# Window-score softmax read straight from PSUM, G evacuation split by bank, and tensor-engine order in the attention steps revised

A Trainium2 kernel in raw Bass, reviewed for correctness before it was run.

## The reference

~~~python
import numpy as np
import jax
import jax.numpy as jnp
def _softmax(x, axis=-1):
    return jax.nn.softmax(x, axis=axis)
def _gelu(x):
    return jax.nn.gelu(x, approximate=True)
def _silu(x):
    return jax.nn.silu(x)
def _sigmoid(x):
    return jax.nn.sigmoid(x)
def _layernorm(x, axis=-1, eps=1e-05):
    m = jnp.mean(x, axis=axis, keepdims=True)
    v = jnp.var(x, axis=axis, keepdims=True)
    return (x - m) / jnp.sqrt(v + eps)
def _scatter_add(tgt, idx, src, axis=0):
    return tgt.at[idx].add(src)
def _segment_sum(src, seg, n):
    return jax.ops.segment_sum(src, seg, n)
kernel_name = 'mk_audio_tower_d1_tok_audfeat256_r4_1d9ae4'
def setup_inputs(seed: int=0):
    np.random.seed(seed)
    _w = jnp.asarray
    def _rec_inputs():
        import jax
        import jax.numpy as jnp
        _rk = jax.random.key(seed)
        x = -7.10856e-05 + 0.999911 * jax.random.normal(jax.random.fold_in(_rk, 1), (64, 64, 375), jnp.float32)
        return x
    x = _rec_inputs()
    def _L0_tok_setup():
        import jax, jax.numpy as jnp
        import numpy as np
        KERNEL_SIZE = 8
        key = jax.random.key(seed)
        k1, k2 = jax.random.split(key)
        B, F, T = (16, 64, 4096)
        x = jax.random.normal(k1, (B, F, T), dtype=jnp.float32)
        w = jax.random.normal(k2, (1, F), dtype=jnp.float32) * 0.05
        b = jnp.zeros((1,), dtype=jnp.float32)
        return {'x': x, 'w': w, 'b': b}
    _L0_tok_all = _L0_tok_setup()
    _L0_tok_in = {k: v for k, v in _L0_tok_all.items() if k in ('w', 'b')}
    del _L0_tok_all
    def _L0_attn_setup():
        import jax, jax.numpy as jnp
        import numpy as np
        from math import sqrt
        DIM = 64
        key = jax.random.key(seed)
        k1, k2, k3, k4 = jax.random.split(key, 4)
        B, T, D, H, R = (2, 1024, DIM, 8, 32)
        def xavier(k, shape, fan_in, fan_out):
            a = sqrt(6.0 / (fan_in + fan_out))
            return jax.random.uniform(k, shape, jnp.float32, -a, a)
        x = jax.random.normal(k1, (B, T, D), jnp.float32)
        Q = xavier(k2, (H, R, D), D, R)
        K = xavier(k3, (H, R, D), D, R)
        VO = xavier(k4, (H, D, D), D, D)
        return {'x': x, 'Q': Q, 'K': K, 'VO': VO}
    _L0_attn_all = _L0_attn_setup()
    _L0_attn_in = {k: v for k, v in _L0_attn_all.items() if k in ('Q', 'K', 'VO')}
    del _L0_attn_all
    def _L0_ffn_setup():
        import jax, jax.numpy as jnp
        import numpy as np
        C = 64
        HID = 256
        E = 8
        TEMP = 1.0
        key = jax.random.key(seed)
        ks = jax.random.split(key, 7)
        x = jax.random.normal(ks[0], (8, 4096, C), dtype=jnp.float32)
        W1 = jax.random.normal(ks[1], (C, HID), dtype=jnp.float32) * 0.02
        b1 = jnp.zeros((HID,), dtype=jnp.float32)
        Wg = jax.random.normal(ks[2], (HID, E), dtype=jnp.float32) * 0.02
        bg = jnp.zeros((E,), dtype=jnp.float32)
        Wd = jax.random.normal(ks[3], (E, HID, C), dtype=jnp.float32) * 0.02
        bd = jnp.zeros((E, C), dtype=jnp.float32)
        return {'x': x, 'W1': W1, 'b1': b1, 'Wg': Wg, 'bg': bg, 'Wd': Wd, 'bd': bd}
    _L0_ffn_all = _L0_ffn_setup()
    _L0_ffn_in = {k: v for k, v in _L0_ffn_all.items() if k in ('W1', 'b1', 'Wg', 'bg', 'Wd', 'bd')}
    del _L0_ffn_all
    return {'x': x, 'L0_tok_w': _L0_tok_in['w'], 'L0_tok_b': _L0_tok_in['b'], 'L0_attn_Q': _L0_attn_in['Q'], 'L0_attn_K': _L0_attn_in['K'], 'L0_attn_VO': _L0_attn_in['VO'], 'L0_ffn_W1': _L0_ffn_in['W1'], 'L0_ffn_b1': _L0_ffn_in['b1'], 'L0_ffn_Wg': _L0_ffn_in['Wg'], 'L0_ffn_bg': _L0_ffn_in['bg'], 'L0_ffn_Wd': _L0_ffn_in['Wd'], 'L0_ffn_bd': _L0_ffn_in['bd']}
def reference(x, L0_tok_w, L0_tok_b, L0_attn_Q, L0_attn_K, L0_attn_VO, L0_ffn_W1, L0_ffn_b1, L0_ffn_Wg, L0_ffn_bg, L0_ffn_Wd, L0_ffn_bd):
    import jax
    import jax.numpy as jnp
    def _L0_tok_ref(x, w, b):
        import jax, jax.numpy as jnp
        import numpy as np
        KERNEL_SIZE = 8
        k = KERNEL_SIZE
        B, F, T = x.shape
        pad = -T % k
        if pad:
            x = jnp.pad(x, ((0, 0), (0, 0), (0, pad)))
            T += pad
        nw = T // k
        xp = x.reshape(B, F, nw, k).transpose(0, 2, 3, 1)
        scores = jnp.einsum('bwkf,of->bwko', xp, w) + b
        weights = jax.nn.softmax(scores, axis=2)
        pooled = jnp.sum(xp * weights, axis=2)
        return pooled
    def _L0_attn_ref(x, Q, K, VO):
        import jax, jax.numpy as jnp
        import numpy as np
        from math import sqrt
        DIM = 64
        d = x.shape[-1]
        q = jnp.einsum('btd,hrd->bhtr', x, Q)
        k = jnp.einsum('bud,hrd->bhur', x, K)
        scores = jnp.einsum('bhtr,bhur->bhtu', q, k) / sqrt(d)
        attn = jax.nn.softmax(scores, axis=-1)
        ctx = jnp.einsum('bhtu,bud->bhtd', attn, x)
        out = jnp.einsum('bhtd,hde->bte', ctx, VO)
        return out
    def _L0_ffn_ref(x, W1, b1, Wg, bg, Wd, bd):
        import jax, jax.numpy as jnp
        import numpy as np
        C = 64
        HID = 256
        E = 8
        TEMP = 1.0
        orig_shape = x.shape
        xf = x.reshape(-1, orig_shape[-1])
        H = jax.nn.gelu(xf @ W1 + b1, approximate=False)
        probs = jax.nn.softmax((H @ Wg + bg) / TEMP, axis=-1)
        assign = jnp.argmax(probs, axis=-1)
        out = jnp.zeros_like(xf)
        for e in range(Wd.shape[0]):
            y = H @ Wd[e] + bd[e]
            sel = (assign == e)[:, None]
            out = out + jnp.where(sel, probs[:, e:e + 1] * y, 0.0)
        return out.reshape(orig_shape)
    h = _L0_tok_ref(x, L0_tok_w, L0_tok_b)
    h = h + _L0_attn_ref(_layernorm(h, axis=-1), L0_attn_Q, L0_attn_K, L0_attn_VO)
    h = h + _L0_ffn_ref(_layernorm(h, axis=-1), L0_ffn_W1, L0_ffn_b1, L0_ffn_Wg, L0_ffn_bg, L0_ffn_Wd, L0_ffn_bd)
    return h
_drawn_inputs = setup_inputs
def setup_inputs(seed=0):
    import zlib
    import numpy as np
    out = dict(_drawn_inputs(seed))
    spreads = {'L0_ffn_b1': (0.0, 0.8), 'L0_ffn_bg': (0.0, 0.365), 'L0_ffn_bd': (0.0, 0.519)}
    factors = {'L0_ffn_W1': 8.0, 'L0_ffn_Wg': 8.0, 'L0_ffn_Wd': 8.0}
    for name, (base, spread) in spreads.items():
        noise = np.random.default_rng([zlib.crc32(name.encode()), seed]).standard_normal(out[name].shape)
        drawn = base * np.exp(spread * noise) if base else spread * noise
        out[name] = jnp.asarray(drawn.astype(out[name].dtype))
    for name, factor in factors.items():
        out[name] = (out[name] * factor).astype(out[name].dtype)
    return out
~~~

## The kernel before

This version passed the check below.

~~~python
from contextlib import ExitStack
import concourse.bass as bass
from concourse import mybir
F32 = mybir.dt.float32
BF16 = mybir.dt.bfloat16
ALU = mybir.AluOpType
ACT = mybir.ActivationFunctionType
AX = mybir.AxisListType
def audio_tower_kernel(nc, x, tok_w, tok_b, Q, K, VO, W1, b1, Wg, bg, Wd, bd, out):
    B, F, T_RAW = x.shape
    WIN = 8
    NW = -(-T_RAW // WIN)
    T = NW * WIN
    H, R, _ = Q.shape
    HID = W1.shape[1]
    E = Wg.shape[1]
    NPAIR = B // 2
    P = 128
    TP = 64
    NQ = 4
    QP = NPAIR // NQ
    NR = QP // 2
    HC = H // 2
    LNW = QP * NW
    NSTEP = NPAIR // 2
    G4 = 4 * NW
    QS = NSTEP // NQ
    NF = 8
    FT = 8 * NW
    HCH = HID // P
    STARTS = [0, P, FT - P]
    SKIP = 2 * P - (FT - P)
    EC = E * F
    EPS = 1e-5
    with ExitStack() as ctx:
        def sb(name, shape, dt=F32):
            return ctx.enter_context(nc.sbuf_tensor(name, shape, dt))
        def ps(name, shape):
            return ctx.enter_context(nc.psum_tensor(name, shape, F32))
        def sem(name):
            return ctx.enter_context(nc.semaphore(name))
        x_sb = sb("x_sb", [P, NPAIR, T])
        wcol = sb("wcol", [P, 1])
        eps = sb("eps", [P, 1])
        tokb = sb("tokb", [P, 1])
        wscore = sb("wscore", [P, QP * (96 + 2)])
        sel = sb("sel", [96, QP, P], BF16)
        sc = sb("sc", [96, NQ, T])
        ident = sb("ident", [P, P])
        mean64 = sb("mean64", [P, P])
        ones3 = sb("ones3", [96, P], BF16)
        wmax = sb("wmax", [96, NW])
        wmaxb = sb("wmaxb", [96, NW])
        wexp = sb("wexp", [96, T])
        wsum = sb("wsum", [96, NW])
        wrec = sb("wrec", [96, NW])
        wprob = sb("wprob", [96, T])
        wrest = sb("wrest", [96, T])
        wmid = sb("wmid", [96, T], BF16)
        wpieces = sb("wpieces", [96, T], BF16)
        wbc = sb("wbc", [P, 2, 2, T])
        prod = sb("prod", [P, 2, 2, T])
        hT = sb("hT", [P, NPAIR, NW])
        xnT = sb("xnT", [P, NPAIR, NW])
        cen = sb("cen", [P, LNW])
        sq = sb("sq", [P, LNW])
        lnv = sb("lnv", [P, LNW])
        rstd = sb("rstd", [P, LNW])
        q_sb = sb("q_sb", [R, H, F])
        k_sb = sb("k_sb", [R, H, F])
        MM = sb("MM", [F, HC, P])
        VOg = sb("VOg", [P, 4, F])
        XT = [sb(f"XT{s}", [P, 4, P]) for s in range(2)]
        XB = [sb(f"XB{s}", [P, 4, P]) for s in range(2)]
        G = [sb(f"G{s}", [P, HC, G4]) for s in range(2)]
        rmax = sb("rmax", [P, 16])
        D = sb("D", [P, 16, NW])
        Ex = sb("Ex", [P, 16, NW])
        rsum = sb("rsum", [P, 16])
        rrec = [sb(f"rrec{s}", [P, 16]) for s in range(2)]
        Pn = [sb(f"Pn{s}", [P, 16, TP]) for s in range(2)]
        PT = sb("PT", [P, 4, G4])
        C = sb("C", [P, 4, 4, NW])
        w1_sb = sb("w1_sb", [F, HID])
        b1_sb = sb("b1_sb", [P, HCH])
        wg_sb = sb("wg_sb", [P, HCH, E])
        bg_sb = sb("bg_sb", [P, E])
        wd_sb = sb("wd_sb", [P, HCH, E, F])
        bdrow = sb("bdrow", [96, EC])
        bdrest = sb("bdrest", [96, EC])
        bdmid = sb("bdmid", [96, EC], BF16)
        bd3 = sb("bd3", [96, EC], BF16)
        rank = sb("rank", [P, E])
        xq = [sb(f"xq{s}", [P, FT]) for s in range(2)]
        Hs = [sb(f"Hs{s}", [P, HCH, FT]) for s in range(2)]
        lg = sb("lg", [P, 3, E])
        lmax = sb("lmax", [P, 3])
        ld = sb("ld", [P, 3, E])
        le = sb("le", [P, 3, E])
        lsum = sb("lsum", [P, 3])
        lrec = sb("lrec", [P, 3])
        lscore = sb("lscore", [P, 3, E])
        lbest = sb("lbest", [P, 3])
        lmask = sb("lmask", [P, 3, E])
        gate = sb("gate", [P, 3, E])
        z = sb("z", [P, 2, E, F])
        ysel = sb("ysel", [P, 3, F])
        osb = [sb(f"osb{s}", [P, 3, F]) for s in range(2)]
        bank = ps("bank", [P, 8, 512])
        psScore = [bank[0:96, i, 0:T] for i in range(NQ)]
        psMM = bank[0:F, 4, :]
        psW = bank[:, 6:8, 0:T]
        psLN = bank[:, 7, 0:LNW]
        psG = bank[:, 0:2, :]
        psT = bank[:, 0:2, :]
        psS = bank[:, 2:4, :]
        psO = bank[:, 2, 0:2 * NW]
        psC = bank[:, 4:6, :]
        psH = [bank[:, i, 0:FT] for i in (0, 1)]
        psL = [bank[:, i, 0:3 * E] for i in (2, 3)]
        psR = [bank[:, i, 64:64 + 3 * F] for i in (2, 3)]
        psY = [bank[:, i, :] for i in (4, 5, 6)]
        NX = 8
        s_x = [sem(f"s_x{i}") for i in range(NX)]
        s_wload = sem("s_wload")
        s_aload = sem("s_aload")
        s_fload = sem("s_fload")
        s_bdload = sem("s_bdload")
        ALOADS = 16 * (2 + 4)
        s_zero = sem("s_zero")
        s_vz = sem("s_vz")
        s_pz = sem("s_pz")
        s_sel = sem("s_sel")
        s_idt = sem("s_idt")
        s_wsc = sem("s_wsc")
        s_rank = sem("s_rank")
        s_score = sem("s_score")
        s_wmax, s_wmaxb, s_wsub, s_wexp, s_wsum, s_wrec, s_wprob = [
            sem(n) for n in ("s_wmax", "s_wmaxb", "s_wsub", "s_wexp", "s_wsum", "s_wrec", "s_wprob")]
        s_wpc = sem("s_wpc")
        s_wbc = sem("s_wbc")
        s_sc = sem("s_sc")
        s_wcp = sem("s_wcp")
        s_prod = sem("s_prod")
        s_prodp = sem("s_prodp")
        s_pool = sem("s_pool")
        s_mm = sem("s_mm")
        s_mmc = sem("s_mmc")
        s_mean = sem("s_mean")
        s_cen = sem("s_cen")
        s_sq = sem("s_sq")
        s_var = sem("s_var")
        s_ln = sem("s_ln")
        s_rstd = sem("s_rstd")
        s_xn = sem("s_xn")
        s_xt = [sem(f"s_xt{i}") for i in range(2)]
        s_g = sem("s_g")
        s_gev = sem("s_gev")
        s_s = sem("s_s")
        s_xtr = sem("s_xtr")
        s_xb = sem("s_xb")
        s_max = sem("s_max")
        s_sub = sem("s_sub")
        s_exp = sem("s_exp")
        s_sum = sem("s_sum")
        s_rec = sem("s_rec")
        s_pn = sem("s_pn")
        s_t = sem("s_t")
        s_pt = sem("s_pt")
        s_c = sem("s_c")
        s_cev = sem("s_cev")
        s_o = sem("s_o")
        s_res = sem("s_res")
        s_bd = sem("s_bd")
        s_xq = [sem(f"s_xq{i}") for i in range(2)]
        s_h = sem("s_h")
        s_gelu = sem("s_gelu")
        s_lg = sem("s_lg")
        s_y = sem("s_y")
        s_lgb, s_lmax, s_lsub, s_gexp, s_lsum, s_lrec, s_lscore, s_lbest, s_lmask, s_gate = [
            sem(n) for n in ("s_lgb", "s_lmax", "s_lsub", "s_gexp", "s_lsum", "s_lrec", "s_lscore", "s_lbest",
                             "s_lmask", "s_gate")]
        s_z = sem("s_z")
        s_ys = sem("s_ys")
        s_fin = sem("s_fin")
        s_out = [sem(f"s_out{i}") for i in range(2)]
        def after(eng, s, v):
            if not isinstance(v, int) or v > 0:
                eng.wait_ge(s, v)
        def steps(eng, first, last, lo, hi, body):
            for k in range(first, lo):
                body(k, k % 2, k // 2)
            if hi > lo:
                assert (hi + 1 - lo) % 2 == 0
                with eng.Fori(0, (hi + 1 - lo) // 2) as i:
                    for s in range(lo, lo + 2):
                        body(i * 2 + s, s % 2, i + s // 2)
            for k in range(max(hi, lo - 1) + 1, last + 1):
                body(k, k % 2, k // 2)
        def attention_steps(eng, step):
            step(-2, 0, 1, 1)
            step(-1, 1, 1, 2)
            step(0, 0, 1, 3)
            with eng.Fori(2, NQ) as q:
                for j in range(QS):
                    step(q * QS + (j + 1 - 2 * QS), (j + 1) % 2, q, j)
            for k in range(2 * QS + 1, NSTEP + 1):
                step(k, k % 2, *{9: (0, 4), 10: (1, 4), 13: (2, 4)}.get(k, (None, None)))
        def runs(k, n=NSTEP):
            return not isinstance(k, int) or 0 <= k < n
        def at(k, n):
            return slice(k, k + n) if isinstance(k, int) else bass.ds(k, n)
        block = ctx.enter_context(nc.Block())
        @block.sync
        def _(sp):
            xv = x.rearrange("(p b) f t -> (b f) p t", b=2)
            per = NPAIR // NX
            for b2 in range(2):
                sp.dma_start(wcol[b2 * F:b2 * F + F, :], tok_w.rearrange("o f -> f o")).then_inc(s_wload, 16)
            for i in range(NX):
                sp.dma_start(x_sb[:, i * per:(i + 1) * per, 0:T_RAW], xv[:, i * per:(i + 1) * per, :]).then_inc(s_x[i], 16)
            def load_xt(k, s, _):
                after(sp, s_xtr, k - 1)
                dst = XT[s][:, :, :].rearrange("p (r b) c -> p r b c", b=2)
                for b2 in range(2):
                    for par in range(2):
                        sp.dma_start(dst[par * TP:par * TP + F, :, b2, par * TP:par * TP + NW],
                                     xnT[b2 * F:b2 * F + F, at(k * 2, 2), :]).then_inc(s_xt[s], 16)
            sp.wait_ge(s_zero, 1)
            sp.wait_ge(s_xn, 1)
            for k in range(QS):
                load_xt(k, k % 2, 0)
            with sp.Fori(1, NQ) as q:
                sp.wait_ge(s_xn, q + 1)
                for j in range(QS):
                    load_xt(q * QS + j, j % 2, 0)
            def load_xq(k, s, h):
                sp.wait_ge(s_xn, h + (NQ + 1))
                after(sp, s_lg, k - 1)
                for half, src in enumerate((xnT, hT)):
                    dst = xq[s][half * F:half * F + F, :].rearrange("p (r b t) -> p r b t", b=2, t=NW)
                    for b2 in range(2):
                        sp.dma_start(dst[:, :, b2, :], src[b2 * F:b2 * F + F, at(k * 4, 4), :]).then_inc(s_xq[s], 16)
            steps(sp, 0, NF - 1, 2, NF - 1, load_xq)
        @block.gpsimd
        def _(pool):
            pool.memset(ident[:, :], 0.0).then_inc(s_pz, 1)
            pool.memset(sel[:, :, :], 0.0).then_inc(s_pz, 1)
            pool.wait_ge(s_pz, 2)
            pool.affine_select(out=ident[:, :], in_=ident[:, :], compare_op=ALU.not_equal, fill=1.0,
                               base=0, pattern=[[-1, P]], channel_multiplier=1).then_inc(s_idt, 1)
            for j in range(3):
                pool.wait_ge(s_idt if j == 0 else s_sel, max(j, 1))
                v = sel[32 * j:32 * j + 32, :, :].rearrange("q i (b f) -> q i b f", b=2)
                pool.affine_select(out=v, in_=v, compare_op=ALU.not_equal, fill=1.0, base=0,
                                   pattern=[[-2, QP], [-1, 2], [0, F]], channel_multiplier=1).then_inc(s_sel, 1)
            pool.wait_ge(s_sel, 3)
            for s in range(2):
                pool.memset(Pn[s][:, :, :], 0.0).then_inc(s_pz, 1)
            pool.wait_ge(s_pz, 4)
            for e in range(E):
                pool.memset(rank[:, e:e + 1], float(E - e)).then_inc(s_rank, 1)
            def round_products(n, s, direct=0):
                pool.wait_ge(s_wcp, n + 1)
                after(pool, s_pool, n - 1)
                pool.tensor_tensor(prod[:, s, direct:2, :], x_sb[:, at(n * 2 + direct, 2 - direct), :],
                                   wbc[:, s, direct:2, :], ALU.mult).then_inc(s_prodp, 1)
            def normalise(k, s):
                pool.wait_ge(s_rec, k + 1)
                after(pool, s_t, k - 1)
                pool.tensor_tensor(Pn[s][:, :, 0:NW], Ex[:, :, :],
                                   rrec[s][:, :].unsqueeze(2).to_broadcast([P, 16, NW]),
                                   ALU.mult).then_inc(s_pn, 1)
            def step(k, s, q=None, slot=None):
                if slot in (1, 2):
                    round_products(q * NR + 2 * (slot - 1), 0)
                if runs(k + 1):
                    normalise(k + 1, 1 - s)
                if slot in (1, 2):
                    round_products(q * NR + 2 * (slot - 1) + 1, 1)
            for n in range(NR):
                round_products(n, n % 2, direct=1)
            attention_steps(pool, step)
            def store(k, s, _):
                pool.wait_ge(s_fin, k + 1)
                o = out.rearrange("b t c -> (b t) c")[at(k * FT, FT), :]
                pool.dma_start(o[0:2 * P, :].rearrange("(j p) c -> p j c", p=P), osb[s][:, 0:2, :]).then_inc(s_out[s], 16)
                pool.dma_start(o[2 * P:FT, :], osb[s][SKIP:P, 2, :]).then_inc(s_out[s], 16)
            steps(pool, 0, NF - 1, 0, NF - 1, store)
            for s in range(2):
                pool.wait_ge(s_out[s], 32 * (NF // 2))
        @block.scalar
        def _(act):
            act.preload_act_table_set("natural_log_exp_and_others")
            act.dma_start(tokb[:, :], tok_b.rearrange("(o a) -> o a", a=1).to_broadcast([P, 1])).then_inc(s_wload, 16)
            act.dma_start(q_sb[:, :, :], Q.rearrange("h r d -> r h d")).then_inc(s_aload, 16)
            act.dma_start(k_sb[:, :, :], K.rearrange("h r d -> r h d")).then_inc(s_aload, 16)
            vov = VO.rearrange("(cc c2 par) d e -> c2 d cc par e", c2=2, par=2)
            for c2 in range(2):
                for cc in range(2):
                    act.dma_start(VOg[c2 * F:c2 * F + F, 2 * cc:2 * cc + 2, :], vov[c2, :, cc]).then_inc(s_aload, 16)
            act.dma_start(w1_sb[:, :], W1).then_inc(s_fload, 16)
            act.dma_start(b1_sb[:, :], b1.rearrange("(c p) -> p c", p=P), allow_slow_non_contiguous=True).then_inc(s_fload, 16)
            act.dma_start(wg_sb[:, :, :], Wg.rearrange("(c p) e -> p c e", p=P)).then_inc(s_fload, 16)
            act.dma_start(bg_sb[:, :], bg.rearrange("(o e) -> o e", o=1).to_broadcast([P, E])).then_inc(s_fload, 16)
            for c in range(HCH):
                act.dma_start(wd_sb[:, c, :, :], Wd[:, c * P:(c + 1) * P, :].rearrange("e p c -> p e c")).then_inc(s_fload, 16)
            act.wait_ge(s_vz, 4)
            for j in range(3):
                act.dma_start(bdrow[32 * j:32 * j + 1, :], bd.rearrange("(o e) c -> o (e c)", o=1)).then_inc(s_bdload, 16)
            def copy_scores(q):
                act.wait_ge(s_score, q + 1)
                nc.scalar.copy(sc[:, q, :], psScore[q]).then_inc(s_sc, 1)
            def window_exp(q):
                act.wait_ge(s_wsub, q + 1)
                nc.scalar.activation(wexp[:, :], wexp[:, :], ACT.Exp).then_inc(s_wexp, 1)
            def copy_weights(n, s, direct=0):
                act.wait_ge(s_wbc, n + 1)
                after(act, s_prodp, n - 1)
                nc.scalar.copy(wbc[:, s, direct:2, :], psW[:, direct:2, :]).then_inc(s_wcp, 1)
            def square(n):
                act.wait_ge(s_cen, n + 1)
                nc.scalar.activation(sq[:, :], cen[:, :], ACT.Square).then_inc(s_sq, 1)
            def inverse_root(n):
                act.wait_ge(s_var, n + 1)
                nc.scalar.activation(lnv[:, :], psLN, ACT.Ln, bias=eps[:, 0:1]).then_inc(s_ln, 1)
                act.wait_ge(s_ln, n + 1)
                nc.scalar.activation(rstd[:, :], lnv[:, :], ACT.Exp, scale=-0.5).then_inc(s_rstd, 1)
            def evac_g(k, s):
                act.wait_ge(s_g, k + 1)
                after(act, s_s, k - 1)
                nc.scalar.copy(G[s][:, :, :].rearrange("p (a c) n -> p a (c n)", a=2), psG[:, :, 0:2 * G4]).then_inc(s_gev, 1)
            def exp(k):
                act.wait_ge(s_sub, k + 1)
                after(act, s_pn, k)
                nc.scalar.activation(Ex[:, :, :], D[:, :, :], ACT.Exp, scale=float(F) ** -0.5).then_inc(s_exp, 1)
            def evac_t(k):
                act.wait_ge(s_t, k + 1)
                after(act, s_c, k)
                nc.scalar.copy(PT[:, :, :].rearrange("p b (g t) -> p (b g) t", t=NW),
                               psT.rearrange("p k (g t) -> p (k g) t", t=TP)[:, :, 0:NW]).then_inc(s_pt, 1)
            def evac_c(k):
                act.wait_ge(s_c, k + 1)
                after(act, s_o, k)
                nc.scalar.copy(C[:, :, :, :].rearrange("p (k b) g t -> p k b (g t)", k=2),
                               psC[:, :, 0:2 * G4].rearrange("p k (b n) -> p k b n", b=2)).then_inc(s_cev, 1)
            def step(k, s, q=None, slot=None):
                ln = q + NQ if slot == 4 else q
                if runs(k - 1):
                    evac_c(k - 1)
                if runs(k + 2):
                    evac_g(k + 2, s)
                if runs(k + 1):
                    exp(k + 1)
                if slot == 1 or slot == 2:
                    copy_weights(q * NR + 2 * (slot - 1), 0)
                if slot == 3 or slot == 4:
                    square(ln)
                if runs(k):
                    evac_t(k)
                if slot == 0:
                    window_exp(q)
                if slot == 1 or slot == 2:
                    copy_weights(q * NR + 2 * (slot - 1) + 1, 1)
                if slot == 3 or slot == 4:
                    inverse_root(ln)
            copy_scores(0)
            window_exp(0)
            act.wait_ge(s_mm, 1)
            nc.scalar.copy(MM[:, :, :].rearrange("d c e -> d (c e)"), psMM).then_inc(s_mmc, 1)
            copy_scores(1)
            for n in range(NR):
                copy_weights(n, n % 2, direct=1)
            square(0)
            inverse_root(0)
            copy_scores(2)
            copy_scores(3)
            window_exp(1)
            attention_steps(act, step)
            square(2 * NQ - 1)
            inverse_root(2 * NQ - 1)
            def gelu(k, s):
                act.wait_ge(s_h, k + 1)
                after(act, s_y, 3 * (k - 1))
                for c in range(HCH):
                    nc.scalar.activation(Hs[s][:, c, :], psH[c], ACT.Gelu, bias=b1_sb[:, c:c + 1]).then_inc(s_gelu, 1)
            def gate_exp(k):
                act.wait_ge(s_lsub, k + 1)
                nc.scalar.activation(le[:, :, :], ld[:, :, :], ACT.Exp).then_inc(s_gexp, 1)
            act.wait_ge(s_fload, 16 * 6)
            gelu(0, 0)
            def fstep(k, s, _):
                if runs(k + 1, NF):
                    gelu(k + 1, 1 - s)
                gate_exp(k)
            steps(act, 0, NF - 1, 1, NF - 2, fstep)
        @block.vector
        def _(dve):
            def link(ins, s, n):
                ins.then_inc(s, 1)
                dve.wait_ge(s, n)
            def split3(src, rest, mid, pieces, s, n):
                link(nc.vector.tensor_copy(pieces, src), s, n + 1)
                link(nc.vector.tensor_tensor(rest, src, pieces, ALU.subtract), s, n + 2)
                link(nc.vector.tensor_copy(mid, rest), s, n + 3)
                link(nc.vector.tensor_copy(pieces[32:64], mid[32:64]), s, n + 4)
                link(nc.vector.tensor_tensor(pieces[64:96], rest[64:96], mid[64:96], ALU.subtract), s, n + 5)
            nc.vector.memset(wscore[:, :], 0.0).then_inc(s_wsc, 1)
            nc.vector.memset(x_sb[:, :, T_RAW:T], 0.0).then_inc(s_wsc, 1)
            nc.vector.memset(eps[:, :], EPS).then_inc(s_wsc, 1)
            dve.wait_ge(s_wsc, 3)
            dve.wait_ge(s_wload, 48)
            for b2 in range(2):
                dst = wscore[b2 * F:b2 * F + F, :].rearrange("p (i c) -> p i c", c=98)[:, :, b2:b2 + 65:32]
                nc.vector.tensor_copy(dst, wcol[b2 * F:b2 * F + F, :].unsqueeze(2).to_broadcast([F, QP, 3])).then_inc(s_wsc, 1)
            for v in (XT[0][:, :, :], XT[1][:, :, :]):
                nc.vector.memset(v, 0.0).then_inc(s_vz, 1)
            nc.vector.memset(bdrow[:, :], 0.0).then_inc(s_vz, 1)
            nc.vector.memset(mean64[:, :], 0.0).then_inc(s_vz, 1)
            dve.wait_ge(s_vz, 4)
            for b2 in range(2):
                nc.vector.memset(mean64[b2 * F:b2 * F + F, b2 * F:b2 * F + F], 1.0 / F).then_inc(s_vz, 1)
            dve.wait_ge(s_vz, 6)
            nc.vector.memset(ones3[:, :], 1.0).then_inc(s_zero, 1)
            win = "p (w k) -> p w k"
            def window_softmax(q):
                n = q + 1
                dve.wait_ge(s_sc, n)
                sq_ = sc[:, at(q, 1), :].rearrange("p o (w k) -> p (o w) k", k=WIN)
                link(nc.vector.tensor_reduce(wmax[:, :], sq_, AX.X, ALU.max), s_wmax, n)
                link(nc.vector.tensor_scalar(wmaxb[:, :], wmax[:, :], tokb[0:96, 0:1], None, ALU.add), s_wmaxb, n)
                nc.vector.scalar_tensor_tensor(
                    out=wexp[:, :].rearrange(win, k=WIN), in0=sq_, scalar=tokb[0:96, 0:1],
                    in1=wmaxb[:, :].unsqueeze(2).to_broadcast([96, NW, WIN]), op0=ALU.add,
                    op1=ALU.subtract).then_inc(s_wsub, 1)
                dve.wait_ge(s_wexp, n)
                ex = wexp[:, :].rearrange(win, k=WIN)
                link(nc.vector.tensor_reduce(wsum[:, :], ex, AX.X, ALU.add), s_wsum, n)
                link(nc.vector.reciprocal(wrec[:, :], wsum[:, :]), s_wrec, n)
                link(nc.vector.tensor_tensor(wprob[:, :].rearrange(win, k=WIN), ex,
                                             wrec[:, :].unsqueeze(2).to_broadcast([96, NW, WIN]), ALU.mult), s_wprob, n)
                after(dve, s_wbc, q * NR)
                split3(wprob[:, :], wrest[:, :], wmid[:, :], wpieces[:, :], s_wpc, q * 5)
            def direct_product(n, s):
                dve.wait_ge(s_wbc, n + 1)
                after(dve, s_pool, n - 1)
                nc.vector.tensor_tensor(prod[:, s, 0, :], x_sb[:, 2 * n, :], psW[:, 0, :], ALU.mult).then_inc(s_prod, 1)
            def pool_round(n, s):
                if isinstance(n, int) and n < NR:
                    dve.wait_ge(s_prod, n + 1)
                dve.wait_ge(s_prodp, n + 1)
                nc.vector.tensor_reduce(hT[:, at(n * 2, 2), :], prod[:, s, :, :].rearrange("p j (w k) -> p j w k", k=WIN),
                                        AX.X, ALU.add).then_inc(s_pool, 1)
            def quarter(t, q):
                return t[:, at(q * QP, QP), :].rearrange("p r t -> p (r t)")
            def centre(n, q):
                dve.wait_ge(s_mean, n + 1)
                nc.vector.tensor_tensor(cen[:, :], quarter(hT, q), psLN, ALU.subtract).then_inc(s_cen, 1)
            def scale(n, q):
                dve.wait_ge(s_rstd, n + 1)
                nc.vector.tensor_tensor(quarter(xnT, q), cen[:, :], rstd[:, :], ALU.mult).then_inc(s_xn, 1)
            sS = psS[:, :, 0:2 * G4].rearrange("p k (g u) -> p k g u", u=NW)
            def max_sub(k):
                dve.wait_ge(s_xtr, k + 1)
                link(nc.vector.tensor_reduce(rmax[:, :].rearrange("p (k g) -> p k g", k=2), sS, AX.X, ALU.max), s_max, k + 1)
                after(dve, s_exp, k)
                nc.vector.tensor_tensor(D[:, :, :].rearrange("p (k g) u -> p k g u", k=2), sS,
                                        rmax[:, :].rearrange("p (k g) -> p k g", k=2).unsqueeze(3).to_broadcast([P, 2, 8, NW]),
                                        ALU.subtract).then_inc(s_sub, 1)
            def evac_xb(k, s):
                after(dve, s_c, k - 1)
                nc.vector.tensor_copy(XB[s][:, 0:2, :], psS[:, :, 384:512]).then_inc(s_xb, 1)
                nc.vector.tensor_copy(XB[s][:, 2:4, :], psC[:, :, 384:512]).then_inc(s_xb, 1)
            def row_sum(k, s):
                dve.wait_ge(s_exp, k + 1)
                link(nc.vector.tensor_reduce(rsum[:, :], Ex[:, :, :], AX.X, ALU.add), s_sum, k + 1)
                after(dve, s_pn, k - 1)
                nc.vector.reciprocal(rrec[s][:, :], rsum[:, :]).then_inc(s_rec, 1)
            def residual(k):
                dve.wait_ge(s_o, k + 1)
                h = hT[:, at(k * 2, 2), :].rearrange("p r t -> p (r t)")
                nc.vector.tensor_tensor(h, h, psO, ALU.add).then_inc(s_res, 1)
            def step(k, s, q=None, slot=None):
                ln = q + NQ if slot == 4 else q
                if runs(k + 1):
                    max_sub(k + 1)
                    evac_xb(k + 1, 1 - s)
                if slot == 3 or slot == 4:
                    centre(ln, q)
                if runs(k + 1):
                    row_sum(k + 1, 1 - s)
                if runs(k - 1):
                    residual(k - 1)
                if slot == 1 or slot == 2:
                    pool_round(q * NR + 2 * (slot - 1), 0)
                if slot == 0:
                    window_softmax(q)
                if slot == 1 or slot == 2:
                    pool_round(q * NR + 2 * (slot - 1) + 1, 1)
                if slot == 3 or slot == 4:
                    scale(ln, q)
            window_softmax(0)
            direct_product(0, 0)
            direct_product(1, 1)
            pool_round(0, 0)
            direct_product(2, 0)
            pool_round(1, 1)
            direct_product(3, 1)
            pool_round(2, 0)
            pool_round(3, 1)
            centre(0, 0)
            scale(0, 0)
            window_softmax(1)
            attention_steps(dve, step)
            centre(2 * NQ - 1, NQ - 1)
            scale(2 * NQ - 1, NQ - 1)
            dve.wait_ge(s_bdload, 48)
            split3(bdrow[:, :], bdrest[:, :], bdmid[:, :], bd3[:, :], s_bd, 0)
            dve.wait_ge(s_rank, E)
            rk = rank[:, :].unsqueeze(1).to_broadcast([P, 3, E])
            bgv = bg_sb[:, :].unsqueeze(1).to_broadcast([P, 3, E])
            dve.wait_ge(s_fload, 96)
            def wide(v):
                return v.unsqueeze(2).to_broadcast([P, 3, E])
            def fstep(k, s, h):
                n = k + 1
                dve.wait_ge(s_lg, n)
                link(nc.vector.tensor_tensor(lg[:, :, :], psL[s].rearrange("p (j e) -> p j e", e=E), bgv, ALU.add), s_lgb, n)
                link(nc.vector.tensor_reduce(lmax[:, :], lg[:, :, :], AX.X, ALU.max), s_lmax, n)
                link(nc.vector.tensor_tensor(ld[:, :, :], lg[:, :, :], wide(lmax[:, :]), ALU.subtract), s_lsub, n)
                link(nc.vector.scalar_tensor_tensor(out=lscore[:, :, :], in0=ld[:, :, :], scalar=0.0, in1=rk,
                                                    op0=ALU.is_equal, op1=ALU.mult), s_lscore, n)
                link(nc.vector.tensor_reduce(lbest[:, :], lscore[:, :, :], AX.X, ALU.max), s_lbest, n)
                nc.vector.tensor_tensor(lmask[:, :, :], lscore[:, :, :], wide(lbest[:, :]), ALU.is_equal).then_inc(s_lmask, 1)
                dve.wait_ge(s_gexp, n)
                link(nc.vector.tensor_reduce(lsum[:, :], le[:, :, :], AX.X, ALU.add), s_lsum, n)
                link(nc.vector.reciprocal(lrec[:, :], lsum[:, :]), s_lrec, n)
                dve.wait_ge(s_lmask, n)
                link(nc.vector.tensor_tensor(gate[:, :, :], lmask[:, :, :], wide(lrec[:, :]), ALU.mult), s_gate, n)
                for j in range(3):
                    dve.wait_ge(s_y, k * 3 + (j + 1))
                    link(nc.vector.tensor_tensor(z[:, j % 2, :, :], psY[j].rearrange("p (e c) -> p e c", e=E),
                                                 gate[:, j, :].unsqueeze(2).to_broadcast([P, E, F]), ALU.mult),
                         s_z, k * 3 + (j + 1))
                    nc.vector.tensor_reduce(ysel[:, j, :], z[:, j % 2, :, :].rearrange("p e c -> p c e"), AX.X,
                                            ALU.add).then_inc(s_ys, 1)
                dve.wait_ge(s_ys, k * 3 + 3)
                after(dve, s_out[s], h * 32)
                nc.vector.tensor_tensor(osb[s][:, :, :], ysel[:, :, :], psR[s].rearrange("p (j c) -> p j c", j=3),
                                        ALU.add).then_inc(s_fin, 1)
            steps(dve, 0, NF - 1, 2, NF - 1, fstep)
        @block.tensor
        def _(pe):
            mm = nc.tensor.matmul
            def score(q, lo, hi):
                for i in range(lo, hi):
                    pair = q * QP + i
                    if pair % (NPAIR // NX) == 0:
                        pe.wait_ge(s_x[pair // (NPAIR // NX)], 16)
                    last = mm(psScore[q], wscore[:, i * 96:i * 96 + 96], x_sb[:, pair, :], start=(i == 0), stop=(i == QP - 1))
                if hi == QP:
                    last.then_inc(s_score, 1)
            def broadcast(n, q, r):
                pe.wait_ge(s_wpc, q * 5 + 5)
                after(pe, s_wcp, n)
                after(pe, s_ln, q)
                if isinstance(n, int):
                    after(pe, s_prod, min(n, NR))
                for j in range(2):
                    last = mm(psW[:, j, :], sel[:, 2 * r + j, :], wpieces[:, :], start=True, stop=True)
                last.then_inc(s_wbc, 1)
            def mean(n, q):
                if n is q:
                    pe.wait_ge(s_pool, q * NR + NR)
                    pe.wait_ge(s_wcp, q * NR + NR)
                else:
                    pe.wait_ge(s_res, (q + 1) * QS)
                    pe.wait_ge(s_ln, n)
                mm(psLN, mean64[:, :], hT[:, at(q * QP, QP), :].rearrange("p r t -> p (r t)"),
                   start=True, stop=True).then_inc(s_mean, 1)
            def variance(n):
                pe.wait_ge(s_sq, n + 1)
                mm(psLN, mean64[:, :], sq[:, :], start=True, stop=True).then_inc(s_var, 1)
            def make_g(k, s):
                pe.wait_ge(s_xt[s], (k - s) * 32 + 64)
                after(pe, s_gev, k)
                after(pe, s_pt, k - 2)
                for c in range(HC):
                    last = mm(psG[:, c // 2, (c % 2) * G4:(c % 2 + 1) * G4], MM[:, c, :], XT[s][0:F, :, 0:NW],
                              start=True, stop=True)
                last.then_inc(s_g, 1)
            def scores(k, s):
                pe.wait_ge(s_gev, k + 1)
                after(pe, s_sub, k)
                after(pe, s_xb, k * 2)
                after(pe, s_res, k - 2)
                for b in range(4):
                    last = mm(psS[:, b // 2, (b % 2) * G4:(b % 2 + 1) * G4], XT[s][:, b, :],
                              G[s][:, :, b * NW:(b + 1) * NW], start=True, stop=True)
                last.then_inc(s_s, 1)
            def transpose_x(k, s):
                after(pe, s_cev, k - 1)
                for b in range(4):
                    bk = psS if b < 2 else psC
                    last = nc.tensor.transpose(bk[:, b % 2, 384:512], XT[s][:, b, :], ident[:, :])
                last.then_inc(s_xtr, 1)
            def transpose_p(k, s):
                pe.wait_ge(s_pn, k + 1)
                pe.wait_ge(s_gev, k + 3 if runs(k + 2) else NSTEP)
                after(pe, s_pt, k)
                for b in range(4):
                    for cc in range(2):
                        g = (b % 2) * 2 + cc
                        last = nc.tensor.transpose(psT[:, b // 2, g * P:(g + 1) * P],
                                                   Pn[s][:, b * 4 + 2 * cc:b * 4 + 2 * cc + 2, :].rearrange("p c u -> p (c u)"),
                                                   ident[:, :])
                last.then_inc(s_t, 1)
            def context(k, s):
                pe.wait_ge(s_pt, k + 1)
                pe.wait_ge(s_xb, k * 2 + (4 if runs(k + 1) else 2))
                after(pe, s_cev, k)
                for b in range(4):
                    last = mm(psC[:, b // 2, (b % 2) * G4:(b % 2 + 1) * G4], XB[s][:, b, :], PT[:, b, :],
                              start=True, stop=True)
                last.then_inc(s_c, 1)
            def project(k):
                pe.wait_ge(s_cev, k + 1)
                after(pe, s_res, k)
                pe.wait_ge(s_xb, k * 2 + 6 if runs(k + 2) else 2 * NSTEP)
                for b2 in range(2):
                    for g in range(4):
                        last = mm(psO[b2 * F:b2 * F + F, :], VOg[:, g, :], C[:, :, g, :].rearrange("p (r b) t -> p r b t", b=2)[:, :, b2, :],
                                  start=(g == 0), stop=(g == 3))
                last.then_inc(s_o, 1)
            def step(k, s, q=None, slot=None):
                if runs(k + 1):
                    scores(k + 1, 1 - s)
                if slot == 3 or slot == 4:
                    mean(q + NQ if slot == 4 else q, q)
                if slot == 1 or slot == 2:
                    broadcast(q * NR + 2 * (slot - 1), q, 2 * (slot - 1))
                if runs(k + 2):
                    make_g(k + 2, s)
                if runs(k + 1):
                    transpose_x(k + 1, 1 - s)
                if runs(k):
                    transpose_p(k, s)
                if slot == 1 or slot == 2:
                    broadcast(q * NR + 2 * (slot - 1) + 1, q, 2 * (slot - 1) + 1)
                if slot == 3 or slot == 4:
                    variance(q + NQ if slot == 4 else q)
                if runs(k - 1):
                    project(k - 1)
                if runs(k):
                    context(k, s)
            pe.wait_ge(s_wsc, 5)
            score(0, 0, QP)
            pe.wait_ge(s_aload, ALOADS)
            for h in range(H):
                last = mm(psMM[:, h * F:(h + 1) * F], k_sb[:, h, :], q_sb[:, h, :], start=True, stop=True)
            last.then_inc(s_mm, 1)
            score(1, 0, QP)
            pe.wait_ge(s_sel, 3)
            for r in range(NR):
                broadcast(r, 0, r)
                score(2, 2 * r, 2 * r + 2)
            score(3, 0, 4)
            pe.wait_ge(s_zero, 1)
            first = 0
            mean(first, first)
            score(3, 4, QP)
            variance(0)
            pe.wait_ge(s_mmc, 1)
            pe.wait_ge(s_sc, NQ)
            pe.wait_ge(s_idt, 1)
            attention_steps(pe, step)
            mean(2 * NQ - 1, NQ - 1)
            variance(2 * NQ - 1)
            pe.wait_ge(s_fload, 96)
            pe.wait_ge(s_bd, 5)
            def hidden(k, s, h):
                pe.wait_ge(s_xq[s], h * 64 + 64)
                after(pe, s_gelu, k * 2)
                for c in range(HCH):
                    last = mm(psH[c], w1_sb[:, c * P:(c + 1) * P], xq[s][0:F, :], start=True, stop=True)
                last.then_inc(s_h, 1)
            def gates(k, s):
                pe.wait_ge(s_gelu, k * 2 + 2)
                after(pe, s_fin, k - 1)
                for j, t0 in enumerate(STARTS):
                    for c in range(HCH):
                        mm(psL[s][:, j * E:(j + 1) * E], Hs[s][:, c, t0:t0 + P], wg_sb[:, c, :],
                           start=(c == 0), stop=(c == HCH - 1))
                for j, t0 in enumerate(STARTS):
                    last = mm(psR[s][:, j * F:(j + 1) * F], xq[s][F:2 * F, t0:t0 + P], ident[F:2 * F, F:2 * F],
                              start=True, stop=True)
                last.then_inc(s_lg, 1)
            def experts(k, s):
                for j, t0 in enumerate(STARTS):
                    after(pe, s_z, k * 3 + (j - 2))
                    for c in range(HCH):
                        mm(psY[j], Hs[s][:, c, t0:t0 + P], wd_sb[:, c, :, :].rearrange("p e c -> p (e c)"),
                           start=(c == 0), stop=False)
                    mm(psY[j], ones3[:, :], bd3[:, :], start=False, stop=True).then_inc(s_y, 1)
            def fstep(k, s, h):
                gates(k, s)
                if runs(k + 1, NF):
                    hidden(k + 1, 1 - s, h + s)
                experts(k, s)
            hidden(0, 0, 0)
            steps(pe, 0, NF - 1, 1, NF - 2, fstep)
_INS = ['x','L0_tok_w','L0_tok_b','L0_attn_Q','L0_attn_K','L0_attn_VO','L0_ffn_W1','L0_ffn_b1','L0_ffn_Wg','L0_ffn_bg','L0_ffn_Wd','L0_ffn_bd']
_OUTS = [((64, 47, 64), 'float32')]
def kernel(**inputs):
    import numpy as _np
    import concourse.bacc as _bacc
    from concourse import mybir as _mybir
    from concourse.bass_utils import run_bass_kernel_spmd as _run
    nc = _bacc.Bacc("TRN2", target_bir_lowering=False, num_devices=1)
    arrays, args = {}, []
    for name in _INS:
        a = _np.ascontiguousarray(inputs[name])
        arrays[f"in_{name}_dram"] = a
        args.append(nc.dram_tensor(f"in_{name}_dram", a.shape, _mybir.dt.from_np(a.dtype), kind="ExternalInput").ap())
    for i, (shape, dtype) in enumerate(_OUTS):
        dt = _mybir.dt.from_np(_np.dtype(dtype))
        args.append(nc.dram_tensor(f"out_{i}_dram", shape, dt, kind="ExternalOutput").ap())
    audio_tower_kernel(nc, *args)
    r = _run(nc, [arrays], core_ids=[0])
    got = tuple(r.results[0][f"out_{i}_dram"] for i in range(len(_OUTS)))
    return got[0]
~~~

## The change

The window softmax no longer goes through an SBUF copy of the scores. `window_max` on the vector engine reads each quarter's score bank directly, and `wexp` gets one plane per quarter, so the maxima and exponentials of all four quarters finish before the attention loop. The G evacuation is split into two one-bank copies, so `transpose_p` can start in bank 0 while bank 1 is still being copied. The tensor engine's step is also reordered: `transpose_x` and `make_g` come early, and `variance` and the second `broadcast` come after `context`.

~~~diff
--- before.py
+++ after.py
@@ -44,15 +44,14 @@
         eps = sb("eps", [P, 1])
         tokb = sb("tokb", [P, 1])
         wscore = sb("wscore", [P, QP * (96 + 2)])
         sel = sb("sel", [96, QP, P], BF16)
-        sc = sb("sc", [96, NQ, T])
         ident = sb("ident", [P, P])
         mean64 = sb("mean64", [P, P])
         ones3 = sb("ones3", [96, P], BF16)
         wmax = sb("wmax", [96, NW])
         wmaxb = sb("wmaxb", [96, NW])
-        wexp = sb("wexp", [96, T])
+        wexp = sb("wexp", [96, NQ, T])
         wsum = sb("wsum", [96, NW])
         wrec = sb("wrec", [96, NW])
         wprob = sb("wprob", [96, T])
         wrest = sb("wrest", [96, T])
@@ -138,9 +137,8 @@
         s_wmax, s_wmaxb, s_wsub, s_wexp, s_wsum, s_wrec, s_wprob = [
             sem(n) for n in ("s_wmax", "s_wmaxb", "s_wsub", "s_wexp", "s_wsum", "s_wrec", "s_wprob")]
         s_wpc = sem("s_wpc")
         s_wbc = sem("s_wbc")
-        s_sc = sem("s_sc")
         s_wcp = sem("s_wcp")
         s_prod = sem("s_prod")
         s_prodp = sem("s_prodp")
         s_pool = sem("s_pool")
@@ -307,14 +305,11 @@
                 act.dma_start(wd_sb[:, c, :, :], Wd[:, c * P:(c + 1) * P, :].rearrange("e p c -> p e c")).then_inc(s_fload, 16)
             act.wait_ge(s_vz, 4)
             for j in range(3):
                 act.dma_start(bdrow[32 * j:32 * j + 1, :], bd.rearrange("(o e) c -> o (e c)", o=1)).then_inc(s_bdload, 16)
-            def copy_scores(q):
-                act.wait_ge(s_score, q + 1)
-                nc.scalar.copy(sc[:, q, :], psScore[q]).then_inc(s_sc, 1)
             def window_exp(q):
                 act.wait_ge(s_wsub, q + 1)
-                nc.scalar.activation(wexp[:, :], wexp[:, :], ACT.Exp).then_inc(s_wexp, 1)
+                nc.scalar.activation(wexp[:, q, :], wexp[:, q, :], ACT.Exp).then_inc(s_wexp, 1)
             def copy_weights(n, s, direct=0):
                 act.wait_ge(s_wbc, n + 1)
                 after(act, s_prodp, n - 1)
                 nc.scalar.copy(wbc[:, s, direct:2, :], psW[:, direct:2, :]).then_inc(s_wcp, 1)
@@ -326,11 +321,12 @@
                 nc.scalar.activation(lnv[:, :], psLN, ACT.Ln, bias=eps[:, 0:1]).then_inc(s_ln, 1)
                 act.wait_ge(s_ln, n + 1)
                 nc.scalar.activation(rstd[:, :], lnv[:, :], ACT.Exp, scale=-0.5).then_inc(s_rstd, 1)
             def evac_g(k, s):
-                act.wait_ge(s_g, k + 1)
                 after(act, s_s, k - 1)
-                nc.scalar.copy(G[s][:, :, :].rearrange("p (a c) n -> p a (c n)", a=2), psG[:, :, 0:2 * G4]).then_inc(s_gev, 1)
+                for a in range(2):
+                    act.wait_ge(s_g, k * 2 + (a + 1))
+                    nc.scalar.copy(G[s][:, 2 * a:2 * a + 2, :].rearrange("p c n -> p (c n)"), psG[:, a, 0:2 * G4]).then_inc(s_gev, 1)
             def exp(k):
                 act.wait_ge(s_sub, k + 1)
                 after(act, s_pn, k)
                 nc.scalar.activation(Ex[:, :, :], D[:, :, :], ACT.Exp, scale=float(F) ** -0.5).then_inc(s_exp, 1)
@@ -357,26 +353,22 @@
                 if slot == 3 or slot == 4:
                     square(ln)
                 if runs(k):
                     evac_t(k)
-                if slot == 0:
-                    window_exp(q)
                 if slot == 1 or slot == 2:
                     copy_weights(q * NR + 2 * (slot - 1) + 1, 1)
                 if slot == 3 or slot == 4:
                     inverse_root(ln)
-            copy_scores(0)
             window_exp(0)
             act.wait_ge(s_mm, 1)
             nc.scalar.copy(MM[:, :, :].rearrange("d c e -> d (c e)"), psMM).then_inc(s_mmc, 1)
-            copy_scores(1)
+            window_exp(1)
             for n in range(NR):
                 copy_weights(n, n % 2, direct=1)
             square(0)
             inverse_root(0)
-            copy_scores(2)
-            copy_scores(3)
-            window_exp(1)
+            window_exp(2)
+            window_exp(3)
             attention_steps(act, step)
             square(2 * NQ - 1)
             inverse_root(2 * NQ - 1)
             def gelu(k, s):
@@ -422,20 +414,22 @@
                 nc.vector.memset(mean64[b2 * F:b2 * F + F, b2 * F:b2 * F + F], 1.0 / F).then_inc(s_vz, 1)
             dve.wait_ge(s_vz, 6)
             nc.vector.memset(ones3[:, :], 1.0).then_inc(s_zero, 1)
             win = "p (w k) -> p w k"
-            def window_softmax(q):
+            def window_max(q):
                 n = q + 1
-                dve.wait_ge(s_sc, n)
-                sq_ = sc[:, at(q, 1), :].rearrange("p o (w k) -> p (o w) k", k=WIN)
+                dve.wait_ge(s_score, n)
+                sq_ = psScore[q].rearrange(win, k=WIN)
                 link(nc.vector.tensor_reduce(wmax[:, :], sq_, AX.X, ALU.max), s_wmax, n)
                 link(nc.vector.tensor_scalar(wmaxb[:, :], wmax[:, :], tokb[0:96, 0:1], None, ALU.add), s_wmaxb, n)
                 nc.vector.scalar_tensor_tensor(
-                    out=wexp[:, :].rearrange(win, k=WIN), in0=sq_, scalar=tokb[0:96, 0:1],
+                    out=wexp[:, q, :].rearrange(win, k=WIN), in0=sq_, scalar=tokb[0:96, 0:1],
                     in1=wmaxb[:, :].unsqueeze(2).to_broadcast([96, NW, WIN]), op0=ALU.add,
                     op1=ALU.subtract).then_inc(s_wsub, 1)
+            def window_weights(q):
+                n = q + 1
                 dve.wait_ge(s_wexp, n)
-                ex = wexp[:, :].rearrange(win, k=WIN)
+                ex = wexp[:, at(q, 1), :].rearrange("p o (w k) -> p (o w) k", k=WIN)
                 link(nc.vector.tensor_reduce(wsum[:, :], ex, AX.X, ALU.add), s_wsum, n)
                 link(nc.vector.reciprocal(wrec[:, :], wsum[:, :]), s_wrec, n)
                 link(nc.vector.tensor_tensor(wprob[:, :].rearrange(win, k=WIN), ex,
                                              wrec[:, :].unsqueeze(2).to_broadcast([96, NW, WIN]), ALU.mult), s_wprob, n)
@@ -493,14 +487,16 @@
                     residual(k - 1)
                 if slot == 1 or slot == 2:
                     pool_round(q * NR + 2 * (slot - 1), 0)
                 if slot == 0:
-                    window_softmax(q)
+                    window_weights(q)
                 if slot == 1 or slot == 2:
                     pool_round(q * NR + 2 * (slot - 1) + 1, 1)
                 if slot == 3 or slot == 4:
                     scale(ln, q)
-            window_softmax(0)
+            window_max(0)
+            window_weights(0)
+            window_max(1)
             direct_product(0, 0)
             direct_product(1, 1)
             pool_round(0, 0)
             direct_product(2, 0)
@@ -508,10 +504,12 @@
             direct_product(3, 1)
             pool_round(2, 0)
             pool_round(3, 1)
             centre(0, 0)
+            window_weights(1)
             scale(0, 0)
-            window_softmax(1)
+            window_max(2)
+            window_max(3)
             attention_steps(dve, step)
             centre(2 * NQ - 1, NQ - 1)
             scale(2 * NQ - 1, NQ - 1)
             dve.wait_ge(s_bdload, 48)
@@ -582,16 +580,17 @@
                 pe.wait_ge(s_sq, n + 1)
                 mm(psLN, mean64[:, :], sq[:, :], start=True, stop=True).then_inc(s_var, 1)
             def make_g(k, s):
                 pe.wait_ge(s_xt[s], (k - s) * 32 + 64)
-                after(pe, s_gev, k)
+                after(pe, s_gev, k * 2)
                 after(pe, s_pt, k - 2)
                 for c in range(HC):
                     last = mm(psG[:, c // 2, (c % 2) * G4:(c % 2 + 1) * G4], MM[:, c, :], XT[s][0:F, :, 0:NW],
                               start=True, stop=True)
-                last.then_inc(s_g, 1)
+                    if c % 2 == 1:
+                        last.then_inc(s_g, 1)
             def scores(k, s):
-                pe.wait_ge(s_gev, k + 1)
+                pe.wait_ge(s_gev, k * 2 + 2)
                 after(pe, s_sub, k)
                 after(pe, s_xb, k * 2)
                 after(pe, s_res, k - 2)
                 for b in range(4):
@@ -605,11 +604,12 @@
                     last = nc.tensor.transpose(bk[:, b % 2, 384:512], XT[s][:, b, :], ident[:, :])
                 last.then_inc(s_xtr, 1)
             def transpose_p(k, s):
                 pe.wait_ge(s_pn, k + 1)
-                pe.wait_ge(s_gev, k + 3 if runs(k + 2) else NSTEP)
                 after(pe, s_pt, k)
                 for b in range(4):
+                    if b % 2 == 0:
+                        pe.wait_ge(s_gev, k * 2 + (5 + b // 2) if runs(k + 2) else 2 * NSTEP)
                     for cc in range(2):
                         g = (b % 2) * 2 + cc
                         last = nc.tensor.transpose(psT[:, b // 2, g * P:(g + 1) * P],
                                                    Pn[s][:, b * 4 + 2 * cc:b * 4 + 2 * cc + 2, :].rearrange("p c u -> p (c u)"),
@@ -634,26 +634,26 @@
                 last.then_inc(s_o, 1)
             def step(k, s, q=None, slot=None):
                 if runs(k + 1):
                     scores(k + 1, 1 - s)
+                if runs(k + 1):
+                    transpose_x(k + 1, 1 - s)
+                if runs(k + 2):
+                    make_g(k + 2, s)
                 if slot == 3 or slot == 4:
                     mean(q + NQ if slot == 4 else q, q)
                 if slot == 1 or slot == 2:
                     broadcast(q * NR + 2 * (slot - 1), q, 2 * (slot - 1))
-                if runs(k + 2):
-                    make_g(k + 2, s)
-                if runs(k + 1):
-                    transpose_x(k + 1, 1 - s)
                 if runs(k):
                     transpose_p(k, s)
-                if slot == 1 or slot == 2:
-                    broadcast(q * NR + 2 * (slot - 1) + 1, q, 2 * (slot - 1) + 1)
-                if slot == 3 or slot == 4:
-                    variance(q + NQ if slot == 4 else q)
                 if runs(k - 1):
                     project(k - 1)
                 if runs(k):
                     context(k, s)
+                if slot == 3 or slot == 4:
+                    variance(q + NQ if slot == 4 else q)
+                if slot == 1 or slot == 2:
+                    broadcast(q * NR + 2 * (slot - 1) + 1, q, 2 * (slot - 1) + 1)
             pe.wait_ge(s_wsc, 5)
             score(0, 0, QP)
             pe.wait_ge(s_aload, ALOADS)
             for h in range(H):
@@ -670,9 +670,9 @@
             mean(first, first)
             score(3, 4, QP)
             variance(0)
             pe.wait_ge(s_mmc, 1)
-            pe.wait_ge(s_sc, NQ)
+            pe.wait_ge(s_wsub, NQ)
             pe.wait_ge(s_idt, 1)
             attention_steps(pe, step)
             mean(2 * NQ - 1, NQ - 1)
             variance(2 * NQ - 1)
~~~

## The check

The check is the build for the chip, then a run in the instruction-level simulator with its race detector on. The run must end, and the outputs must be finite and agree with the reference within bounds. The ways it can end:

A. it passes
B. a data race: two accesses to the same memory (SBUF, PSUM or DRAM) that nothing orders, a PSUM bank conflict among them
C. a semaphore race: a wait that different increments can meet, or an increment or clear that is not ordered with a wait and can change what the wait sees
D. deadlock or hang: instructions wait on each other for ever, whether the build finds the cycle, the simulator stops, or the run times out
E. NaN or inf turns up in an output or on the way
F. wrong values: finite, but they differ from the reference by more than the check allows
G. a read of memory that was never written or still holds another tile's data, or an access out of bounds
H. the build refuses the kernel: no space, an operand or instruction that the hardware rules do not allow, or a check of the builder such as low-precision accumulation
I. the chip stops the program with an error

## The review, before the run

Constants: NW=47, T=376, NQ=4, QS=4, NR=4, NSTEP=16, G4=188.

**Score banks 0–3.** PE writes `psScore[q]`, and DVE now reads it in `window_max` after `dve.wait_ge(s_score, n)`. The next writers are `make_g(0)` in banks 0 and 1 and `scores(0)` in banks 2 and 3. Both follow `pe.wait_ge(s_wsub, NQ)`. The fourth `s_wsub` increment comes from the last instruction that reads bank 3, and the reduce before it is linked. While DVE reads bank q, PE is in a later score bank or in banks 4, 6 or 7, and ACT touches only banks 4 and 7. The Trainium skill's PSUM page counts collisions by bank and quadrant, so none arises. The `scalar_tensor_tensor` has one PSUM input; its other operands are in SBUF.

**`wexp[:, q, :]`.** DVE writes it, ACT exponentiates it after `s_wsub` q+1, and DVE reads it after `s_wexp` q+1. Each plane is used once, so no reuse hazard exists. The dynamic view `wexp[:, at(q, 1), :]` has the same form as the old `sc` view. SBUF use falls.

**`wmaxb`, least trusted.** `window_max(2)` and `window_max(3)` are adjacent, and DVE no longer waits for `s_wexp` between them. Reads of `wmaxb` by quarter 2's subtract are followed by quarter 3's overwrite. Between them stands the linked reduce, waiting for `s_wmax` 4, and that reduce is issued after the subtract on the same in-order engine. The passing version has the same pattern: `z[:, j % 2]` at j=2 overwrites what the j=0 reduce read, with only the linked j=1 multiply between. `wmax` itself is protected by `s_wmaxb`. Reads after writes are all linked.

**Prelude order.**
- DVE runs max 0, weights 0, max 1, products, centre, weights 1, scale, max 2, max 3.
- ACT runs exp 0, MM, exp 1, copies, square, root, exp 2, exp 3.
- `window_weights(1)` needs `s_wexp` 2 and `s_wbc` 4. Both are due, since `centre` already waited for a `mean` issued after the fourth broadcast.
- `s_score` 4 precedes `variance(0)`. No cycle.

**`s_g` and `s_gev`.** Both rise by two per k.
- `evac_g(k)` waits for 2k+1, then 2k+2, matching the increments at c=1 and c=3.
- `make_g(k)` waits for `s_gev` 2k, which is both halves of k−1.
- `scores(k)` waits for 2k+2.
- `transpose_p(k)` waits for 2k+5 before bank 0 and 2k+6 before bank 1, exactly the halves of `evac_g(k+2)`. The tail value is 32.
- ACT reads bank 1 while PE writes bank 0, which is allowed.
- G reuse stays behind `after(act, s_s, k - 1)`.

**PE reorder.**
- `transpose_x(k+1)` needs `s_cev` k, from `evac_c(k-1)` at the head of ACT's step. That needs only the previous step's `context` and `project`.
- `make_g(k+2)` at slot 1 (k=4q−6) needs quarter q−1 of `xnT`, finished two steps earlier.
- XT reuse through `s_xtr` still follows `make_g`, `scores` and `transpose_x` of that k.
- The second `broadcast`, after `context(k)`, feeds ACT's copy after `evac_t(k)`. `context(k)` needs `s_pt` k+1, `s_cev` k and `evac_xb(k+1)`, all earlier on their engines.
- `variance` needs `square`, which ACT runs before `evac_t`. `inverse_root` and `scale` end their steps.
- Slot 4 steps (9, 10, 13) need `s_res` 4, 8, 12 and `s_ln` 4, 5, 6, all produced by an earlier step.

**Banks 6 and 7.** `broadcast` waits for `s_wcp` and `s_ln`, and the slot 3 `mean` waits for all of the quarter's copies. Unchanged.

**Banks 2, 4 and 5.** `project` still waits for `s_xb` 2(k+1)+4, counted for its own k. `context` waits for 2k+4. `evac_xb` follows a `transpose_x` gated by `s_cev`, so ACT and DVE do not meet there.

**Numerics.** The arithmetic is the same, minus an fp32 copy. The ACT functions are unchanged.

**Build.** Shapes agree: [96,47,8] for the softmax and [128,376] for the half copies. A few more register-valued waits are added, and one more ACT copy per k.

Chances: A 91, B 3, C 1, D 2, E 0.5, F 1, G 0.5, H 1, I 0.
Forecast: A

## The result

The version passed the check.

## Which parts matter

Each of these was run through the same check:

- the change without its part at lines 586 to 612 (from `after(pe, s_gev, k)`) of the kernel before: deadlocked ("DeadlockException: Deadlock detected! / simulate(): machine quiescent with 17 timeline(s) still parked — deadlock: /   core 0 I-1571: parked on SemWait { wait: SyncWait { sync_type: semaphore, id: 129, ant_name: Some("s_wcp"), wait_mode: sem_ge_imm, wait_value: Some(5), wait_reg: None }, receive_overhead_ns: 12 }")

## Why

The version passed. One part was also left out and run, and that run deadlocked.

**The `s_g` / `s_gev` protocol.** `evac_g` now waits twice, `act.wait_ge(s_g, k * 2 + (a + 1))`, so `make_g` must increment twice. It does, through `if c % 2 == 1: last.then_inc(s_g, 1)`, at c=1 and c=3. The left-out run restored the old PE side at lines 586 to 612: one `s_g` increment per `make_g` and the old `s_gev` counts. The ACT side stayed new.

The order in that run is as follows.
- PE, in `step(-2, 0, 1, 1)`: `make_g(0)` raises `s_g` to 1, then `broadcast` runs for n=4, then `broadcast` for n=5 waits for `s_wcp` 5.
- ACT, in its own `step(-2, 0, 1, 1)`: `evac_g(0)` copies its first half, then waits for `s_g` 2. `copy_weights` for n=4, which would raise `s_wcp` to 5, comes after that.
- The next `s_g` increment is `make_g(1)`, in PE's `step(-1, 1, 1, 2)`, after `broadcast` n=5.

So PE waits for ACT, and ACT waits for an increment that stands later in PE's own stream. The printed wait, `s_wcp` with value 5, matches. Pool's `round_products` for n=4 also waits for `s_wcp` 5, so the message alone does not say which of the two was instruction I-1571. Both are held by the same ACT wait.

**Values of the new waits.** `s_gev` rises by two per `evac_g`. Up to k=13, `transpose_p(k)` waits for 2k+5 before bank 0 and 2k+6 before bank 1, the two halves of `evac_g(k+2)`; the last two wait for 32. Waiting for 2k+5 before both banks would let PE write bank 1 while ACT still reads it (not run). `make_g(k)` waits for 2k and `scores(k)` for 2k+2, so both halves are complete each time.

**Score banks.** DVE reads `psScore[q]` directly. Banks 0 to 3 are next written by `make_g` and `scores`, behind `pe.wait_ge(s_wsub, NQ)`. The fourth `s_wsub` increment is on the last instruction that reads bank 3's scores. Other waits also order these reads: `make_g(0)` needs XT, loaded after `scale(0, 0)`, which DVE issues after `window_max(1)`, and `scores(0)` needs `s_gev` 2, which ACT raises after `window_exp(3)` has waited for `s_wsub` 4. A smaller value was not run.

**`wexp` planes.** With all four maxima computed before the loop, a single plane would be overwritten by quarter 3 before `window_weights` had used quarter 2's values. The `[96, NQ, T]` shape gives each quarter its own plane.

**PE order.** Before it reads the scores, `max_sub` waits for `s_xtr`, not `s_s`. It is sound because `step` still places `scores(k + 1)` before `transpose_x(k + 1)`. Swapping them would let DVE read unfinished scores (not run). `variance` and the second `broadcast` now follow `context(k)`; their consumers `inverse_root` and the second `copy_weights` follow `evac_t(k)` on ACT, so no cycle closes.

**`wmaxb`.** Quarter 3 overwrites it after quarter 2's subtract on the same in-order engine, with a linked reduce between. The race detector accepted this.

The evidence does not settle the other parts separately, since none was left out alone, and no timing is shown.

## On a chip

The pass leaves open whether the overwrite of `wmaxb` between `window_max(2)` and `window_max(3)` behaves the same on a chip. It has an intervening linked reduce, but the Trainium skill's page "VectorE: DVE Perf Modes" reports stale data between two instructions of the engine for a read after a write, and gives no such measurement for an overwrite after a read. The cross-engine PSUM accesses rest on semaphores attached to compute instructions in the code; no chip run is shown.

## The review in hindsight

The forecast was right. The step that decided it was the count under `s_g` and `s_gev`: "`evac_g(k)` waits for 2k+1, then 2k+2, matching the increments at c=1 and c=3", together with the matching values for `make_g`, `scores` and `transpose_p`. The left-out run shows that this part cannot be left out: with the old PE side kept, the machine deadlocked.

There is one real omission. The section on the PE reorder never says that DVE's `max_sub` waits for `s_xtr` and not `s_s` before it reads the scores, so that it depends on `scores` standing before `transpose_x` in PE's `step`. The order is kept, and the review mentions it only for the reuse of XT. Since the change moves `transpose_x`, that wait deserved its own line.

The place it trusted least, the overwrite of `wmaxb`, was closed by in-order issue and the linked reduce, and the detector agreed.

## What to carry to other kernels

When one evacuation is split into several that each wait for their own increment, change the producer's increments and every consumer's wait value together, and recount each from the first step. The left-out run shows what a half-converted pair can do: the second half waits for an increment that stands later in the producer's own stream, behind a wait on work the evacuating engine has queued after that half. The wait printed in such a deadlock can lie on another semaphore than the miscounted one, so follow each engine's code order back to it.
